# Symmetrised thresholded similarity update of tokens, then a top-two expert layer

A Trainium2 kernel in raw Bass, and a series of changes to it. Each change is traced through the code, then its result is given.

The kernel builds a 512 by 512 similarity per batch on the tensor engine, finds a threshold per row with a counting search shared by the scalar and vector engines, and adds the masked sigmoid matrix and its transpose to a scaled and shifted copy of x. It then normalises each token row, scores eight experts and scatters the row to `routed` with two indirect DMAs per 128-token tile from the gpsimd queue. A loop over the experts then loads blocks of 128 rows, runs a gated two-layer network with operands split into high and low parts, and accumulates the result into `out` by DMA. Each engine has its own program, and explicit counting semaphores order all sharing between engines. Many buffers are views of `work`, `raw` and `S`, and the tensors allocated after `part1.close()` take over the space released there.

## The inputs

The reference program's inputs, by name, type and shape:

~~~text
x: float32 [4, 512, 512]
ctx_512: float32 [4, 512, 128]
g_xattn: float32 [1]
g_ffn: float32 [1]
L0_xattn_Wq: float32 [128, 128]
L0_xattn_Wk: float32 [128, 128]
L0_xattn_gamma_raw: float32 []
L0_ffn_gate_w: float32 [8, 512]
L0_ffn_w1: float32 [8, 1024, 512]
L0_ffn_w2: float32 [8, 512, 1024]
L0_ffn_w3: float32 [8, 1024, 512]
~~~

## The kernel

This version passes the check below. Parts that the changes do not touch are left out, as marked.

~~~python
from contextlib import ExitStack
import concourse.bass as bass
from concourse import mybir
F32 = mybir.dt.float32
F32R = mybir.dt.float32r
BF16 = mybir.dt.bfloat16
I8 = mybir.dt.int8
I32 = mybir.dt.int32
U32 = mybir.dt.uint32
ALU = mybir.AluOpType
ACT = mybir.ActivationFunctionType
AX = mybir.AxisListType
P = 128
B, N, D = 4, 512, 512
TOKENS = B * N
TB = N // P
TILES = B * TB
HALF = TILES // 2
KTH = int(N * 0.3)
SIM_SCALE = 1.0 / (32.0 ** 0.5 * 4.0)
EPS = 1e-5
XBUFS = 3
EARLY = 2
E, I = 8, 1024
DC = D // P
IC = I // P
COLS = 512
REGION = TOKENS + P
META = D
ROW = D + E + 1
GROUPS, OPS, OPW = 3, 4, 1024
SEARCH = 4
ON_VECTOR = 2
WINDOW = 8
AIM = KTH - (WINDOW + 1) / 2
ON_POOL = 10
BIG = 3.0e38
W2_BY_ACT = 2
MOST_BLOCKS = 2 * TOKENS // P + E
def build(nc, x, ctxT, wqT, wkT, gateT, weights, gains, out):
    routed = nc.dram_tensor("routed", (E * REGION, ROW), F32).ap()
# ... lines 42 to 45 left out
    with stack:
        def sb(name, shape, dt=F32, on=stack):
            return on.enter_context(nc.sbuf_tensor(name, shape, dt))
        def sem(name):
            return stack.enter_context(nc.semaphore(name))
# ... lines 51 to 65 left out
        S = sb("S", [P, TILES, N], F32, part1)
# ... lines 67 to 99 left out
        settled = sb("settled", [P, 1], F32, part1)
        settled_i = sb("settled_i", [P, 1], I32, part1)
        max8 = sb("max8", [P, 8], F32, part1)
        ln_stats = sb("ln_stats", [P, TB, 6], F32, part1)
# ... lines 104 to 107 left out
        ln_s = sb("ln_s", [P, B, TB], F32, part1)
        ln_o = sb("ln_o", [P, 2, B, TB], F32, part1)
        score = sb("score", [P, TB, E], F32, part1)
        best = sb("best", [P, TB, 8], F32, part1)
        best_at = sb("best_at", [P, TB, 8], U32, part1)
        best_f = sb("best_f", [P, TB, 2], F32, part1)
        lead = sb("lead", [P, TB, 2], F32, part1)
        share = sb("share", [P, TB, 2], F32, part1)
        expert_no = sb("expert_no", [P, TB, 2, E], F32, part1)
        chosen = sb("chosen", [P, TB, 2, E], F32, part1)
        weighed = sb("weighed", [P, TB, 2, E], F32, part1)
        mask = sb("mask", [P, TB, E], BF16, part1)
        before = sb("before", [P, B + 1, E], BF16, part1)
        mask_sum = sb("mask_sum", [P, E], F32, part1)
        region_row = sb("region_row", [P, TB, E], F32, part1)
        place = sb("place", [P, TB, E], F32, part1)
        place_of = sb("place_of", [P, TB, 2, E], F32, part1)
        place_f = sb("place_f", [P, TB, 2], F32, part1)
        place_i = sb("place_i", [P, B, TB, 2], I32, part1)
        token_no = sb("token_no", [P, TILES], I32, part1)
        blk_i = sb("blk_i", [P, E], I32, part1)
        blk_j = sb("blk_j", [P, E], I32, part1)
        blk_f = sb("blk_f", [P, E], F32, part1)
        blk_1 = sb("blk_1", [P, E], F32, part1)
        table_f = sb("table_f", [P, 5 * E], F32, part1)
        part1.close()
        xtile = sb("xtile", [P, ROW])
        xT_hi = sb("xT_hi", [P, DC, P], F32R)
        xT_lo = sb("xT_lo", [P, DC, P], F32R)
        hT_hi = sb("hT_hi", [P, 2, COLS], F32R)
        hT_lo = sb("hT_lo", [P, 2, COLS], F32R)
        act_g = sb("act_g", [P, 2, COLS])
        h = sb("h", [P, 2, COLS])
        y = sb("y", [P, D])
        w_hi.append(sb("w2_hi", [P, OPS, OPW], F32R))
        w_lo.append(sb("w2_lo", [P, OPS, OPW], F32R))
        ctx_sb = work[:, 0:2048].rearrange("p (b n) -> p b n", b=B)
        QT, KT = ([work[:, first + 512 * k:first + 512 * (k + 1)] for k in range(2)] for first in (3072, 4096))
        flags = [work[:, 3072 + 256 * k:3328 + 256 * k].bitcast(BF16) for k in range(ON_VECTOR)]
        signs = [work[:, 3840 + 128 * k:3968 + 128 * k].bitcast(I8) for k in range(2 * (HALF - ON_VECTOR))]
        masked = [work[:, N * k:N * (k + 1)] for k in range(ON_POOL + 4)]
        below = [raw[:, 2, TB * D + 128 * k:TB * D + 128 * (k + 1)].bitcast(I8) for k in range(TILES)]
        left_over = masked[0]
        A = [work[:, 2048 * k:2048 * (k + 1)].rearrange("p (i n) -> p i n", i=TB) for k in range(2)]
        S_flat = S[:, :, :].rearrange("p t n -> p (t n)")
        rows = [rows_own] + [part[:, at:at + TB * ROW].rearrange("p (i n) -> p i n", i=TB)
                             for part, at in ((work, 4096), (S_flat, 0), (S_flat, TB * ROW))]
        xfT = [work[:, 4096 + TB * ROW + D * k:4096 + TB * ROW + D * (k + 1)] for k in range(2)]
        xb = [xb_own[:, k, :, :] for k in range(XBUFS - 1)] + [raw[:, 2, 0:TB * D].rearrange("p (i n) -> p i n", i=TB)]
        bank = [stack.enter_context(nc.psum_tensor(f"bank{k}", [P, COLS], F32)) for k in range(8)]
        GATE, UP, Y_BANK, X_BANK = (0, 2), (1, 3), 7, 6
        H_BANK = (4, 5)
        scores_ps = bank[6][:, 0:TB * E].rearrange("p (i e) -> p i e", e=E)
        rank_ps = bank[7][:, 0:TB * E].rearrange("p (i e) -> p i e", e=E)
        total_ps = bank[0][:, 0:E]
        settled_ps = bank[6][0:1, 64:65]
        wqk_in, gate_in, gain_in_s = sem("wqk_in"), sem("gate_in"), sem("gain_in_s")
        ctx_in = [sem(f"ctx_in{b}") for b in range(B)]
        x_in = [sem(f"x_in{k}") for k in range(XBUFS)]
        raw_in = [sem(f"raw_in{q}") for q in range(GROUPS)]
        raw_in_0 = [sem(f"raw_in_0_{q}") for q in range(GROUPS)]
        consts = sem("consts")
        qk_mm, qk_out, sim_mm, sim_out = sem("qk_mm"), sem("qk_out"), sem("sim_mm"), sem("sim_out")
        sim_moments, sd_set = sem("sim_moments"), sem("sd_set")
        probe_set = [sem("probe_set0"), sem("probe_set1")]
# ... lines 173 to 178 left out
        ln1_set, ln2_set, pads_in = sem("ln1_set"), sem("ln2_set"), sem("pads_in")
        sig_set, A_set, AA_mm, x1_set = sem("sig_set"), sem("A_set"), sem("AA_mm"), sem("x1_set")
        x1_stored = [sem(f"x1_stored{k}") for k in range(XBUFS)]
        rows_set, xfT_mm, xfT_out, scores_mm = sem("rows_set"), sem("xfT_mm"), sem("xfT_out"), sem("scores_mm")
        lead_set, share_set, mask_set, rank_mm = sem("lead_set"), sem("share_set"), sem("mask_set"), sem("rank_mm")
# ... lines 184 to 194 left out
        def entry(eng, row, e, least, most):
            return eng.value_load(table[0:1, bass.ds(e + row * E, 1)], min_val=least, max_val=most)
        def blocks(eng, e):
            first = entry(eng, 0, e, 0, MOST_BLOCKS - 1)
            end = entry(eng, 1, e, 1, MOST_BLOCKS)
            return eng.Fori(first, end)
        block = stack.enter_context(nc.Block())
        @block.sync
        def _(sp):
# ... lines 204 to 207 left out
            for b in range(XBUFS):
                sp.dma_start(xb[b][:, :, :], x_tiles[b]).then_inc(x_in[b], 16)
            sp.dma_start(gate_w[:, :, :], gateT).then_inc(gate_in, 16)
            for q in range(2):
                sp.dma_start(raw[:, q, :], w_groups[0, q]).then_inc(raw_in_0[q], 16)
            for b in range(B):
                k = b % XBUFS
                sp.wait_ge(x1_set, TB * (b + 1))
                sp.dma_start(out_tiles[b], xb[k][:, :, :]).then_inc(x1_stored[k], 16)
                if b + XBUFS < B:
                    sp.wait_ge(x1_stored[k], 16)
                    sp.wait_ge(rows_set, b + 1)
                    sp.dma_start(xb[k][:, :, :], x_tiles[b + XBUFS]).then_inc(x_in[k], 16)
            sp.wait_ge(x1_stored[XBUFS - 1], 16)
            sp.wait_ge(routed_in[XBUFS - 1], 16 * 2 * TB)
            sp.dma_start(raw[:, 2, :], w_groups[0, 2]).then_inc(raw_in_0[2], 16)
            sp.wait_ge(table_set, 1)
            with sp.Fori(0, E) as e:
                at = entry(sp, 4, e, 0, E * REGION - P)
                sp.dma_start(routed[bass.ds(at, P), :], pad[:, :]).then_inc(pads_in, 16)
                sp.wait_ge(pads_in, e * 16 + 16)
                for b in range(B):
                    sp.wait_ge(routed_in[b], 16 * 2 * TB)
                first = entry(sp, 0, e, 0, MOST_BLOCKS - 1)
                some = entry(sp, 3, e, 1, REGION // P)
                with sp.Fori(0, some) as j:
                    sp.wait_ge(xtile_free, first + j + 1)
                    sp.dma_start(xtile[:, :], routed[bass.ds(e * REGION + j * P, P), :]).then_inc(xtile_in, 16)
            end = sp.value_load(table[0:1, 2 * E - 1:2 * E], min_val=1, max_val=MOST_BLOCKS)
            sp.wait_ge(xtile_free, end + 1)
            sp.dma_start(xtile[:, :], routed[0:P, :]).then_inc(xtile_in, 16)
        @block.gpsimd
        def _(pool):
# ... lines 241 to 268 left out
            def then(instruction):
                steps[0] += 1
                instruction.then_inc(pool_step, 1)
                pool.wait_ge(pool_step, steps[0])
            def scales(k, b, stats, done):
                pool.wait_ge(stats, b + 1)
                then(nc.gpsimd.tensor_scalar(ln_v[:, k, b, :], ln_mv[:, k, b, :, 1], EPS, 1.0, ALU.add, ALU.mult))
                then(nc.gpsimd.tensor_tensor(ln_r[:, k, b, :], ln_v[:, k, b, :], rsqrt_pow[:, :], ALU.pow))
                then(nc.gpsimd.tensor_tensor(ln_m[:, k, b, :], ln_r[:, k, b, :], ln_mv[:, k, b, :, 0], ALU.mult))
                if k == 0:
                    nc.gpsimd.tensor_scalar(ln_s[:, b, :], ln_r[:, k, b, :], c1, 1.0, ALU.mult, ALU.add)
                nc.gpsimd.tensor_scalar(ln_o[:, k, b, :], ln_m[:, k, b, :], neg_c1 if k == 0 else -1.0, 1.0,
                                        ALU.mult, ALU.mult).then_inc(done, 1)
            def route(b):
                pool.wait_ge(place_set, b + 1)
                for i in range(TB):
                    for k in range(2):
                        nc.gpsimd.indirect_dma_start(
                            routed, bass.IndirectOffsetOnAxis(ap=place_i[:, b, i, k:k + 1], axis=0),
                            rows[b][:, i, :], None, bounds_check=E * REGION - 1, oob_is_err=True,
                        ).then_inc(routed_in[b], 16)
            pool.wait_ge(gains_set, 1)
            for b in range(EARLY):
                scales(0, b, ln1_stats, ln1_set)
                pool.drain()
                for i in range(TB):
                    nc.gpsimd.tensor_scalar(xb[b][:, i, :], xb[b][:, i, :], ln_s[:, b, i:i + 1],
                                            ln_o[:, 0, b, i:i + 1], ALU.mult, ALU.add).then_inc(base_set, 1)
            for n in range(ON_POOL):
                pool.wait_ge(flagged, n + 1)
                nc.gpsimd.tensor_tensor(masked[n], masked[n], S[:, TILES - ON_POOL + n, :], ALU.add).then_inc(masked_pool, 1)
            for q in range(2):
                for j in range(OPS):
                    pool.wait_ge(hi_set[q], j + 1)
                    nc.gpsimd.tensor_tensor(w_lo[q][:, j, :], raw[:, q, j * OPW:(j + 1) * OPW], w_hi[q][:, j, :].bitcast(F32),
                                            ALU.subtract).then_inc(lo_set[q], 1)
            scales(0, 2, ln1_stats, ln1_set)
            scales(1, 0, ln2_stats, ln2_set)
# ... lines 307 to 316 left out
            for k in range(XBUFS):
                pool.wait_ge(x1_stored[k], 16 * len(range(k, B, XBUFS)))
            def add_blocks(e):
                with blocks(pool, e) as g:
                    pool.wait_ge(y_set, g + 1)
                    nc.gpsimd.tensor_tensor(y_row[:, :], token_out[:, :], no_shift[:, :], ALU.add)
                    pool.drain()
                    nc.gpsimd.indirect_dma_start(
                        out, bass.IndirectOffsetOnAxis(ap=y_row[:, 0:1], axis=0), y[:, :], None,
                        bounds_check=TOKENS + P - 1, oob_is_err=True, compute_op=ALU.add,
                    ).then_inc(y_added, 16)
            def split_w2(e):
                pool.wait_ge(raw_in[2], e * 16 + 16)
                nc.gpsimd.tensor_tensor(arrived[:, :], no_shift[:, :], no_shift[:, :], ALU.add)
                for j in range(OPS):
                    if j >= W2_BY_ACT:
                        nc.gpsimd.tensor_scalar(w_hi[2][:, j, :], raw[:, 2, j * OPW:(j + 1) * OPW], 1.0, 1.0, ALU.mult, ALU.mult).then_inc(hi_set[2], 1)
                    pool.wait_ge(hi_set[2], e * OPS + OPS + j + 1)
                    nc.gpsimd.tensor_tensor(w_lo[2][:, j, :], raw[:, 2, j * OPW:(j + 1) * OPW], w_hi[2][:, j, :].bitcast(F32),
                                            ALU.subtract).then_inc(lo_set[2], 1)
            with pool.Fori(0, E - 1) as e:
                for q in range(GROUPS):
                    pool.wait_ge(lo_set[q], OPS * e + OPS)
                    pool.dma_start(raw[:, q, :], w_groups[bass.ds(e + 1, 1), q, :, :].squeeze(0)).then_inc(raw_in[q], 16)
                add_blocks(e)
                split_w2(e)
# ... lines 343 to 346 left out
        def _(pe):
            pe.wait_ge(wqk_in, 32)
            def project(b):
                pe.wait_ge(ctx_in[b], 16)
                nc.tensor.matmul(bank[4 + b % 2 * 2][:, :], wq[:, :], ctx_sb[:, b, :], start=True, stop=True)
                nc.tensor.matmul(bank[5 + b % 2 * 2][:, :], wk[:, :], ctx_sb[:, b, :], start=True, stop=True).then_inc(qk_mm, 1)
            project(0)
            project(1)
            for b in range(B):
                pe.wait_ge(qk_out, b + 1)
                for i in range(TB):
                    if b > 0:
                        pe.wait_ge(sim_out, TB * (b - 1) + i + 1)
                    nc.tensor.matmul(bank[i][:, :], QT[b % 2][:, i * P:(i + 1) * P], KT[b % 2], start=True, stop=True).then_inc(sim_mm, 1)
                if b + 2 < B:
                    project(b + 2)
            pe.wait_ge(settled_set, 1)
            pe.wait_ge(consts, 1)
            nc.tensor.matmul(settled_ps, ones_f[:, :], settled[:, :], start=True, stop=True).then_inc(settled_mm, 1)
            def add_transposed(b, tiles):
                At = A[b % 2]
                pe.wait_ge(A_set, b + 1)
                for i in tiles:
                    if b > 0:
                        pe.wait_ge(x1_set, TB * (b - 1) + i + 1)
                    nc.tensor.matmul(bank[i][:, :], ident[:, :], At[:, i, :], start=True, stop=False)
                    for j in range(TB):
                        last = nc.tensor.matmul(bank[i][:, j * P:(j + 1) * P], At[:, j, i * P:(i + 1) * P],
                                                ident[:, :], start=False, stop=(j == TB - 1))
                    last.then_inc(AA_mm, 1)
            def scores(b):
                pe.wait_ge(rows_set, b + 1)
                if b == 0:
                    pe.wait_ge(gate_in, 16)
                def transpose_tile(i):
                    if TB * b + i >= 2:
                        pe.wait_ge(xfT_out, TB * b + i - 1)
                    for c in range(DC):
                        last = nc.tensor.transpose(bank[4 + i % 2][:, c * P:(c + 1) * P], rows[b][:, i, c * P:(c + 1) * P], ident[:, :])
                    last.then_inc(xfT_mm, 1)
                transpose_tile(0)
                for i in range(TB):
                    if i + 1 < TB:
                        transpose_tile(i + 1)
                    pe.wait_ge(xfT_out, TB * b + i + 1)
                    for c in range(DC):
                        last = nc.tensor.matmul(scores_ps[:, i, :], xfT[i % 2][:, c * P:(c + 1) * P], gate_w[:, c, :],
                                                start=(c == 0), stop=(c == DC - 1))
                    last.then_inc(scores_mm, 1)
            def ranks(b):
                pe.wait_ge(mask_set, b + 1)
                for i in range(TB):
                    nc.tensor.matmul(rank_ps[:, i, :], upper[:, :], mask[:, i, :], start=True, stop=False)
                    for j in range(i):
                        nc.tensor.matmul(rank_ps[:, i, :], ones_b[:, :], mask[:, j, :], start=False, stop=False)
                    last = nc.tensor.matmul(rank_ps[:, i, :], ones_b[:, :], before[:, b, :], start=False, stop=True)
                last.then_inc(rank_mm, 1)
            add_transposed(0, range(TB))
            add_transposed(1, range(TB))
# ... lines 406 to 413 left out
            ranks(B - 1)
            nc.tensor.matmul(total_ps, ones_b[:, :], before[:, B, :], start=True, stop=True).then_inc(total_mm, 1)
            def three(out_ap, hi, lo, hi_w, lo_w, start, stop):
                nc.tensor.matmul(out_ap, hi, hi_w, start=start, stop=False)
                nc.tensor.matmul(out_ap, lo, hi_w, start=False, stop=False)
                return nc.tensor.matmul(out_ap, hi, lo_w, start=False, stop=stop)
            def transpose_x(n):
                pe.wait_ge(xtile_in, n * 16)
                for c in range(DC):
                    last = nc.tensor.transpose(bank[X_BANK][:, c * P:(c + 1) * P], xtile[:, c * P:(c + 1) * P], ident[:, :])
                last.then_inc(xT_mm, 1)
            def first_layer(s, which, c):
                into = (GATE if which == 0 else UP)[s]
                cols = slice(which * COLS, (which + 1) * COLS)
                last = three(bank[into][:, :], xT_hi[:, c, :], xT_lo[:, c, :], w_hi[s][:, c, cols], w_lo[s][:, c, cols],
                             c == 0, c == DC - 1)
                if c == DC - 1:
                    last.then_inc((gate_mm if which == 0 else up_mm)[s], 1)
            def transpose_h(s):
                for c in range(DC):
                    last = nc.tensor.transpose(bank[H_BANK[s]][:, c * P:(c + 1) * P], h[:, s, c * P:(c + 1) * P], ident[:, :])
                last.then_inc(hT_mm[s], 1)
            def second_layer(chunks):
                for k in chunks:
                    s, cols = k // DC, slice(k % DC * P, (k % DC + 1) * P)
                    w_cols = slice(k % 2 * COLS, (k % 2 + 1) * COLS)
                    last = three(bank[Y_BANK][:, :], hT_hi[:, s, cols], hT_lo[:, s, cols], w_hi[2][:, k // 2, w_cols],
                                 w_lo[2][:, k // 2, w_cols], k == 0, k == IC - 1)
                return last
# ... lines 443 to 480 left out
        def _(act):
# ... lines 482 to 487 left out
            def projected(b):
                act.wait_ge(qk_mm, b + 1)
                if b >= 2:
                    act.wait_ge(sim_mm, TB * (b - 1))
                nc.scalar.activation(QT[b % 2], bank[4 + b % 2 * 2][:, :], ACT.Copy)
                nc.scalar.activation(KT[b % 2], bank[5 + b % 2 * 2][:, :], ACT.Copy).then_inc(qk_out, 1)
            projected(0)
            projected(1)
            for b in range(B):
                for i in range(TB):
                    act.wait_ge(sim_mm, b * TB + i + 1)
                    nc.scalar.activation(S[:, b * TB + i, :], bank[i][:, :], ACT.Copy).then_inc(sim_out, 1)
                if b + 2 < B:
                    projected(b + 2)
            with act.Fori(0, SEARCH) as k:
                for half in range(2):
                    act.wait_ge(probe_set[half], k + 1)
                    for n in range(ON_VECTOR, HALF):
                        t = half * HALF + n
                        last = nc.scalar.activation(signs[half * (HALF - ON_VECTOR) + n - ON_VECTOR], S[:, t, :], ACT.Sign, bias=probe[:, t, 0:1], scale=-1.0,
                                                    accum_out=act_sum[:, t:t + 1])
                    last.then_inc(act_counted[half], 1)
            act.wait_ge(probe_final, 1)
            def count_masked(t, at, turn):
                return nc.scalar.activation(below[turn], at, ACT.Sign,
                                            bias=small[:, 6:7], scale=1.0, accum_out=act_sum[:, t:t + 1])
            def split_high(q, steps):
                for j in steps:
                    nc.scalar.activation(w_hi[q][:, j, :], raw[:, q, j * OPW:(j + 1) * OPW], ACT.Copy).then_inc(hi_set[q], 1)
            turn = 0
            act.wait_ge(raw_in_0[0], 16)
            for n in range(max(ON_POOL, TILES - ON_POOL)):
                if n < TILES - ON_POOL:
                    act.wait_ge(masked_own, n + 1)
                    last = count_masked(n, masked[ON_POOL + n % 4], turn).then_inc(own_counted, 1)
                    turn += 1
                if n < ON_POOL:
                    act.wait_ge(masked_pool, n + 1)
                    last = count_masked(TILES - ON_POOL + n, masked[n], turn)
                    turn += 1
                if n < OPS:
                    split_high(0, [n])
            last.then_inc(all_counted, 1)
            def sigmoids(b):
                if b >= 2:
                    act.wait_ge(AA_mm, TB * (b - 1))
                act.wait_ge(thr_set, 1)
                nc.scalar.activation(A[b % 2], S[:, b * TB:(b + 1) * TB, :], ACT.Sigmoid, scale=SIM_SCALE).then_inc(sig_set, 1)
            def xfT_copies(b):
                for i in range(TB):
                    act.wait_ge(xfT_mm, TB * b + i + 1)
                    if TB * b + i >= 2:
                        act.wait_ge(scores_mm, TB * b + i - 1)
                    nc.scalar.activation(xfT[i % 2], bank[4 + i % 2][:, :], ACT.Copy).then_inc(xfT_out, 1)
            def normal_rows(b):
                act.wait_ge(ln2_set, b + 1)
                if b >= 2:
                    act.wait_ge(A_set, b)
                for i in range(TB):
                    last = nc.scalar.activation(rows[b][:, i, 0:D], xb[b % XBUFS][:, i, :], ACT.Identity,
                                                bias=ln_o[:, 1, b, i:i + 1], scale=ln_r[:, 1, b, i:i + 1])
                last.then_inc(rows_set, 1)
            def late_base(b):
                act.wait_ge(ln1_set, b + 1)
                for i in range(TB):
                    nc.scalar.activation(xb[b % XBUFS][:, i, :], xb[b % XBUFS][:, i, :], ACT.Identity,
                                         bias=ln_o[:, 0, b, i:i + 1], scale=ln_s[:, b, i:i + 1]).then_inc(base_set, 1)
            def shares(b):
                act.wait_ge(lead_set, b + 1)
                nc.scalar.activation(share[:, :, :], lead[:, :, :], ACT.Sigmoid).then_inc(share_set, 1)
            sigmoids(0)
            sigmoids(1)
            act.wait_ge(raw_in_0[1], 16)
            split_high(1, range(OPS))
            sigmoids(2)
            normal_rows(0)
            xfT_copies(0)
            for b in range(1, B):
                if b + 2 < B:
                    sigmoids(b + 2)
                shares(b - 1)
                normal_rows(b)
                xfT_copies(b)
                if b == 1:
                    late_base(2)
                    late_base(3)
            shares(B - 1)
            nc.scalar.preload_act_table(ACT.Silu)
            act.wait_ge(total_mm, 1)
            act.wait_ge(routed_in[1], 16 * 2 * TB)
            act.wait_ge(raw_in_0[2], 16)
            split_high(2, range(OPS))
            def x_high(n):
                act.wait_ge(xT_mm, n)
                nc.scalar.activation(xT_hi[:, :, :], bank[X_BANK][:, :].rearrange("p (c n) -> p c n", c=DC), ACT.Copy).then_inc(xhi_set, 1)
            def silu(s, nth):
                act.wait_ge(gate_mm[s], nth)
                nc.scalar.activation(act_g[:, s, :], bank[GATE[s]][:, :], ACT.Silu).then_inc(silu_set[s], 1)
            def h_high(s, nth):
                act.wait_ge(hT_mm[s], nth)
                nc.scalar.activation(hT_hi[:, s, :], bank[H_BANK[s]][:, :], ACT.Copy).then_inc(hhi_set[s], 1)
            act.wait_ge(table_set, 1)
            x_high(1)
            with act.Fori(0, E) as e:
                change = entry(act, 2, e, 0, 1 << 20)
                arrived = act.snap(e * 16 + 16)
                with blocks(act, e) as g:
                    nth = act.snap(g + 1)
# ... lines 596 to 614 left out
        def _(dve):
            V = nc.vector
            def stats(k, b, done):
                for i in range(TB):
                    V.bn_stats(ln_stats[:, i, :], xb[b % XBUFS][:, i, :])
                dve.drain()
                for i in range(TB):
                    last = V.bn_aggr(ln_mv[:, k, b, i, :], ln_stats[:, i, :])
                last.then_inc(done, 1)
                dve.drain()
            def x_stats(b):
                dve.wait_ge(x_in[b % XBUFS], 16 * (b // XBUFS + 1))
                stats(0, b, ln1_stats)
            V.memset(low[:, :, 1], 360.0)
            V.memset(high[:, :, 1], 20.0)
            def first_probes(half):
                ts = slice(half * HALF, (half + 1) * HALF)
                dve.wait_ge(sd_set, half + 1)
                V.scalar_tensor_tensor(probe[:, ts, 0], sim_sd[:, ts], 0.5, sim_mv[:, ts, 0], ALU.mult, ALU.add).then_inc(probe_set[half], 1)
                V.scalar_tensor_tensor(low[:, ts, 0], sim_sd[:, ts], -0.66, sim_mv[:, ts, 0], ALU.mult, ALU.add)
                V.scalar_tensor_tensor(high[:, ts, 0], sim_sd[:, ts], 1.54, sim_mv[:, ts, 0], ALU.mult, ALU.add)
            for b in range(B):
# ... lines 637 to 639 left out
                if b % 2 == 1:
                    dve.drain()
                    for t in range(TB * (b - 1), TB * (b + 1)):
                        last = V.bn_aggr(sim_mv[:, t, :], sim_stats[:, t // TB, t % TB, :])
                    last.then_inc(sim_moments, 1)
                if b == 1:
                    x_stats(0)
# ... lines 647 to 655 left out
            dve.drain()
            V.tensor_scalar(neg_c1, c1, -1.0, None, ALU.mult).then_inc(gains_set, 1)
            with dve.Fori(0, SEARCH) as k:
                for half in range(2):
# ... lines 660 to 695 left out
            def flag(place, t):
                return V.tensor_scalar(masked[place], S[:, t, :], probe[:, t, 0:1], -BIG, ALU.is_ge, ALU.mult)
            def add_own(t):
                V.tensor_tensor(masked[ON_POOL + t % 4], masked[ON_POOL + t % 4], S[:, t, :], ALU.add).then_inc(masked_own, 1)
            def top_pool(n):
                dve.wait_ge(masked_pool, n + 1)
                V.max(top8[:, own + n, :], masked[n])
# ... lines 703 to 725 left out
            dve.drain()
            V.tensor_reduce(settled[:, :], pick[:, :, :], AX.XY, ALU.add).then_inc(settled_set, 1)
            dve.drain()
            V.tensor_tensor(pick[:, :, :], pick[:, :, :], top8[:, :, :], ALU.mult)
# ... lines 730 to 753 left out
            def mask_A(b):
                dve.wait_ge(sig_set, b + 1)
                for i in range(TB):
                    t = b * TB + i
                    last = V.scalar_tensor_tensor(A[b % 2][:, i, :], S[:, t, :], thr[:, t:t + 1], A[b % 2][:, i, :],
                                                  ALU.is_ge, ALU.mult)
                last.then_inc(A_set, 1)
            def x1(b):
                for i in range(TB):
                    dve.wait_ge(AA_mm, TB * b + i + 1)
                    dve.wait_ge(base_set, TB * b + i + 1)
                    V.scalar_tensor_tensor(xb[b % XBUFS][:, i, :], bank[i][:, :], c2, xb[b % XBUFS][:, i, :],
                                           ALU.mult, ALU.add).then_inc(x1_set, 1)
                dve.drain()
                stats(1, b, ln2_stats)
            def choose(b):
# ... lines 770 to 775 left out
                for i in range(TB):
                    V.max_index(best_at[:, i, :], best[:, i, :], score[:, i, :])
                V.tensor_tensor(lead[:, :, 0], best[:, :, 0], best[:, :, 1], ALU.subtract)
                V.tensor_tensor(lead[:, :, 1], best[:, :, 1], best[:, :, 0], ALU.subtract).then_inc(lead_set, 1)
                dve.drain()
                V.tensor_copy(best_f[:, :, :], best_at[:, :, 0:2])
                dve.drain()
                V.tensor_tensor(chosen[:, :, :, :], expert_no[:, :, :, :], best_f[:, :, :].unsqueeze(3).to_broadcast([P, TB, 2, E]), ALU.is_equal)
                dve.drain()
                V.tensor_tensor(mask[:, :, :], chosen[:, :, 0, :], chosen[:, :, 1, :], ALU.add)
                V.tensor_reduce(mask_sum[:, :], chosen[:, :, :, :].rearrange("p i k e -> p e (i k)"), AX.X, ALU.add)
                dve.drain()
                V.tensor_tensor(before[:, b + 1, :], before[:, b, :], mask_sum[:, :], ALU.add).then_inc(mask_set, 1)
                dve.wait_ge(share_set, b + 1)
                V.tensor_scalar(share[:, :, :], share[:, :, :], tanh_f, None, ALU.mult)
                dve.drain()
                V.tensor_tensor(weighed[:, :, :, :], chosen[:, :, :, :], share[:, :, :].unsqueeze(3).to_broadcast([P, TB, 2, E]), ALU.mult)
                dve.drain()
                V.tensor_tensor(rows[b][:, :, META:META + E], weighed[:, :, 0, :], weighed[:, :, 1, :], ALU.add)
                V.tensor_copy(rows[b][:, :, ROW - 1].bitcast(I32), token_no[:, b * TB:(b + 1) * TB])
                dve.wait_ge(rank_mm, b + 1)
                V.tensor_tensor(place[:, :, :], rank_ps, region_row[:, :, :], ALU.add)
                dve.drain()
                V.tensor_tensor(place_of[:, :, :, :], chosen[:, :, :, :], place[:, :, :].unsqueeze(2).to_broadcast([P, TB, 2, E]), ALU.mult)
                dve.drain()
                V.tensor_reduce(place_f[:, :, :], place_of[:, :, :, :], AX.X, ALU.add)
                dve.drain()
                V.tensor_copy(place_i[:, b, :, :], place_f[:, :, :]).then_inc(place_set, 1)
            def split_low(q, n, steps):
                for j in steps:
                    dve.wait_ge(hi_set[q], (n - 1) * OPS + j + 1)
                    V.tensor_tensor(w_lo[q][:, j, :], raw[:, q, j * OPW:(j + 1) * OPW], w_hi[q][:, j, :].bitcast(F32),
                                    ALU.subtract).then_inc(lo_set[q], 1)
            mask_A(0)
            mask_A(1)
            x_stats(2)
            x1(0)
            mask_A(2)
            x1(1)
            choose(0)
            x_stats(3)
            mask_A(3)
            for b in range(2, B):
                x1(b)
                choose(b - 1)
            choose(B - 1)
            dve.wait_ge(total_mm, 1)
            V.tensor_tensor(table_f[:, 4 * E:5 * E], total_ps, region_row[:, 0, :], ALU.add)
            V.tensor_scalar(blk_f[:, :], total_ps, float(P - 1), None, ALU.add)
            dve.drain()
            V.tensor_copy(blk_i[:, :], blk_f[:, :])
# ... lines 827 to 845 left out
            def x_low(n):
                dve.wait_ge(xhi_set, n)
                V.tensor_copy(meta_next[:, :], xtile[:, META:META + E])
                V.tensor_copy(token_next[:, :], xtile[:, ROW - 1:ROW].bitcast(I32)).then_inc(xtile_free, 1)
                V.tensor_tensor(xT_lo[:, :, :], bank[X_BANK][:, :].rearrange("p (c n) -> p c n", c=DC), xT_hi[:, :, :].bitcast(F32),
                                ALU.subtract).then_inc(xT_set, 1)
            def take_meta():
                dve.drain()
                V.tensor_copy(meta_now[:, :], meta_next[:, :])
                V.tensor_copy(token_now[:, :], token_next[:, :])
                dve.drain()
            def product(s, nth):
                dve.wait_ge(silu_set[s], nth)
                dve.wait_ge(up_mm[s], nth)
                V.tensor_tensor(h[:, s, :], bank[UP[s]][:, :], act_g[:, s, :], ALU.mult).then_inc(h_set[s], 1)
            def h_low(s, nth):
                dve.wait_ge(hhi_set[s], nth)
                V.tensor_tensor(hT_lo[:, s, :], bank[H_BANK[s]][:, :], hT_hi[:, s, :].bitcast(F32), ALU.subtract).then_inc(hT_set[s], 1)
            x_low(1)
            take_meta()
            split_low(2, 1, range(OPS))
            with dve.Fori(0, E) as e:
                change = entry(dve, 2, e, 0, 1 << 20)
                after = dve.snap(e + 2)
                with blocks(dve, e) as g:
# ... lines 871 to 881 left out
                    dve.wait_ge(y_added, g * 16 + 16)
                    V.tensor_scalar(y[:, :], bank[Y_BANK][:, :], meta_now[:, bass.ds(e, 1)], None, ALU.mult).then_inc(y_out, 1)
                    V.tensor_copy(token_out[:, :], token_now[:, :]).then_inc(y_set, 1)
                    take_meta()
# ... lines 886 to 891 left out
def kernel(x, ctx_512, g_xattn, g_ffn, L0_xattn_Wq, L0_xattn_Wk, L0_xattn_gamma_raw, L0_ffn_gate_w,
# ... lines 893 to 896 left out
    def plain(a):
        return np.ascontiguousarray(np.asarray(a))
# ... lines 899 to 911 left out
    aps = [nc.dram_tensor(k, a.shape, mybir.dt.from_np(a.dtype), kind="ExternalInput").ap() for k, a in arrays.items()]
    out = nc.dram_tensor("out", (TOKENS + P, D), F32, kind="ExternalOutput").ap()
# ... lines 914 to 917 left out
~~~

## The check

Each version is built for the chip and then run in the instruction-level simulator with its race detector on. The run must end, and the outputs must be finite and agree with the reference within bounds. A version can fail by a data race (a PSUM bank conflict among them), a semaphore race, a deadlock, NaN or inf, wrong values, a read of memory that it has not written, or a refusal by the build. The simulator fills memory that was never written with NaN and refuses most reads of bytes that still belong to an earlier tile.

## Change 1, to the kernel above

~~~diff
--- before.py
+++ after.py
@@ -284,7 +284,7 @@
                 for i in range(TB):
                     for k in range(2):
                         nc.gpsimd.indirect_dma_start(
-                            routed, bass.IndirectOffsetOnAxis(ap=place_i[:, b, i, k:k + 1], axis=0),
+                            routed, bass.IndirectOffsetOnAxis(ap=place_i[:, b % 2, i, k:k + 1], axis=0),
                             rows[b][:, i, :], None, bounds_check=E * REGION - 1, oob_is_err=True,
                         ).then_inc(routed_in[b], 16)
             pool.wait_ge(gains_set, 1)
~~~

The change makes route(b) take its scatter offsets from place_i[:, b % 2] instead of place_i[:, b]. Two things are to be checked: whether the wait on place_set orders the offset read after the write of the slot that is read, and whether that slot holds, for every b, the places that choose(b) computed for the tokens in rows[b].

`choose(b)` writes `place_i[:, b, :, :]` and raises `place_set` to b + 1. `route(b)` waits for that count before its eight DMAs. `route(2)` now reads slot 0, written before the count reached 1, so waiting for 3 covers that write. The offset read is ordered.

Slot 0, however, holds the places of the tokens in `rows[0]`. `route(0)` has already issued its scatters of `rows[0]` to those rows of `routed`. `route(2)` sends `rows[2]` to the same rows, index by index, and `route(3)` likewise repeats the rows of `route(1)`.

Both are writes by DMA. The Trainium skill's DMA page says that a later descriptor, even on the same engine and queue, does not wait for an earlier one's write; only the full completion count does. `route(2)` itself waits on `place_set`, and the printed wait on `routed_in[0]` stands in the sync engine's expert loop, behind `table_set`. So two unordered writes hit the same rows of `routed`. The second fault, that the places of batches 2 and 3 stay unfilled, would show only when `xtile` is loaded from them, which comes later. The version races on `routed`.

Verdict: it fails with a data race.

Result: the version failed with a data race.

~~~text
RaceCondition: Single-core race (core 0)
WRITE(routed) without proper synchronization with prior op WRITE(routed) that updates routed_in0 to 16, but this WRITE only waited on routed_in0 >= 0. Both are SDMA packets (numbered per (queue, engine) ring, over the whole run, in the order their producers registered them): prior is packet #1 on SWDGE queue 0 (qPoolDynamic) engine 0; current is packet #17 on SWDGE queue 0 (qPoolDynamic) engine 0: same ring (engine 0), but no packet from #1 up to (not including) #17 carries DMB or WB, and a bit on the later packet itself orders nothing before it. Remedy: DMB or WB on the earlier packet (or one [cut]
[cut]
~~~

## Change 2, to the kernel above

~~~diff
--- before.py
+++ after.py
@@ -123,7 +123,7 @@
         place = sb("place", [P, TB, E], F32, part1)
         place_of = sb("place_of", [P, TB, 2, E], F32, part1)
         place_f = sb("place_f", [P, TB, 2], F32, part1)
-        place_i = sb("place_i", [P, B, TB, 2], I32, part1)
+        place_i = sb("place_i", [P, 2, TB, 2], I32, part1)
         token_no = sb("token_no", [P, TILES], I32, part1)
         blk_i = sb("blk_i", [P, E], I32, part1)
         blk_j = sb("blk_j", [P, E], I32, part1)
@@ -149,9 +149,7 @@
         below = [raw[:, 2, TB * D + 128 * k:TB * D + 128 * (k + 1)].bitcast(I8) for k in range(TILES)]
         left_over = masked[0]
         A = [work[:, 2048 * k:2048 * (k + 1)].rearrange("p (i n) -> p i n", i=TB) for k in range(2)]
-        S_flat = S[:, :, :].rearrange("p t n -> p (t n)")
-        rows = [rows_own] + [part[:, at:at + TB * ROW].rearrange("p (i n) -> p i n", i=TB)
-                             for part, at in ((work, 4096), (S_flat, 0), (S_flat, TB * ROW))]
+        rows = [rows_own, work[:, 4096:4096 + TB * ROW].rearrange("p (i n) -> p i n", i=TB)]
         xfT = [work[:, 4096 + TB * ROW + D * k:4096 + TB * ROW + D * (k + 1)] for k in range(2)]
         xb = [xb_own[:, k, :, :] for k in range(XBUFS - 1)] + [raw[:, 2, 0:TB * D].rearrange("p (i n) -> p i n", i=TB)]
         bank = [stack.enter_context(nc.psum_tensor(f"bank{k}", [P, COLS], F32)) for k in range(8)]
@@ -284,8 +282,8 @@
                 for i in range(TB):
                     for k in range(2):
                         nc.gpsimd.indirect_dma_start(
-                            routed, bass.IndirectOffsetOnAxis(ap=place_i[:, b, i, k:k + 1], axis=0),
-                            rows[b][:, i, :], None, bounds_check=E * REGION - 1, oob_is_err=True,
+                            routed, bass.IndirectOffsetOnAxis(ap=place_i[:, b % 2, i, k:k + 1], axis=0),
+                            rows[b % 2][:, i, :], None, bounds_check=E * REGION - 1, oob_is_err=True,
                         ).then_inc(routed_in[b], 16)
             pool.wait_ge(gains_set, 1)
             for b in range(EARLY):
@@ -382,7 +380,7 @@
                     if TB * b + i >= 2:
                         pe.wait_ge(xfT_out, TB * b + i - 1)
                     for c in range(DC):
-                        last = nc.tensor.transpose(bank[4 + i % 2][:, c * P:(c + 1) * P], rows[b][:, i, c * P:(c + 1) * P], ident[:, :])
+                        last = nc.tensor.transpose(bank[4 + i % 2][:, c * P:(c + 1) * P], rows[b % 2][:, i, c * P:(c + 1) * P], ident[:, :])
                     last.then_inc(xfT_mm, 1)
                 transpose_tile(0)
                 for i in range(TB):
@@ -542,9 +540,9 @@
             def normal_rows(b):
                 act.wait_ge(ln2_set, b + 1)
                 if b >= 2:
-                    act.wait_ge(A_set, b)
-                for i in range(TB):
-                    last = nc.scalar.activation(rows[b][:, i, 0:D], xb[b % XBUFS][:, i, :], ACT.Identity,
+                    act.wait_ge(routed_in[b - 2], 16 * 2 * TB)
+                for i in range(TB):
+                    last = nc.scalar.activation(rows[b % 2][:, i, 0:D], xb[b % XBUFS][:, i, :], ACT.Identity,
                                                 bias=ln_o[:, 1, b, i:i + 1], scale=ln_r[:, 1, b, i:i + 1])
                 last.then_inc(rows_set, 1)
             def late_base(b):
@@ -562,6 +560,7 @@
             sigmoids(2)
             normal_rows(0)
             xfT_copies(0)
+            late_base(2)
             for b in range(1, B):
                 if b + 2 < B:
                     sigmoids(b + 2)
@@ -569,12 +568,10 @@
                 normal_rows(b)
                 xfT_copies(b)
                 if b == 1:
-                    late_base(2)
                     late_base(3)
             shares(B - 1)
             nc.scalar.preload_act_table(ACT.Silu)
             act.wait_ge(total_mm, 1)
-            act.wait_ge(routed_in[1], 16 * 2 * TB)
             act.wait_ge(raw_in_0[2], 16)
             split_high(2, range(OPS))
             def x_high(n):
@@ -791,8 +788,8 @@
                 dve.drain()
                 V.tensor_tensor(weighed[:, :, :, :], chosen[:, :, :, :], share[:, :, :].unsqueeze(3).to_broadcast([P, TB, 2, E]), ALU.mult)
                 dve.drain()
-                V.tensor_tensor(rows[b][:, :, META:META + E], weighed[:, :, 0, :], weighed[:, :, 1, :], ALU.add)
-                V.tensor_copy(rows[b][:, :, ROW - 1].bitcast(I32), token_no[:, b * TB:(b + 1) * TB])
+                V.tensor_tensor(rows[b % 2][:, :, META:META + E], weighed[:, :, 0, :], weighed[:, :, 1, :], ALU.add)
+                V.tensor_copy(rows[b % 2][:, :, ROW - 1].bitcast(I32), token_no[:, b * TB:(b + 1) * TB])
                 dve.wait_ge(rank_mm, b + 1)
                 V.tensor_tensor(place[:, :, :], rank_ps, region_row[:, :, :], ALU.add)
                 dve.drain()
@@ -800,7 +797,7 @@
                 dve.drain()
                 V.tensor_reduce(place_f[:, :, :], place_of[:, :, :, :], AX.X, ALU.add)
                 dve.drain()
-                V.tensor_copy(place_i[:, b, :, :], place_f[:, :, :]).then_inc(place_set, 1)
+                V.tensor_copy(place_i[:, b % 2, :, :], place_f[:, :, :]).then_inc(place_set, 1)
             def split_low(q, n, steps):
                 for j in steps:
                     dve.wait_ge(hi_set[q], (n - 1) * OPS + j + 1)
~~~

The change keeps rows and place_i in two buffers each, makes normal_rows(b) wait on routed_in[b - 2], moves late_base(2) ahead of the loop and drops the later routed_in[1] wait. Two things are to be checked: whether every write into a reused rows or place_i buffer follows the completed scatters of batch b - 2, and whether each routed_in[b - 2] wait depends only on scalar-engine work issued before it.

`normal_rows(b)` writes columns 0 to D of `rows[b % 2]`. For b >= 2 it first waits for `routed_in[b - 2]` at 16 * 2 * TB = 128, which is all eight scatters of batch b - 2. The transposes that read the buffer are finished too, since `xfT_copies(b - 2)` waited for their `xfT_mm` counts earlier in the scalar program. `choose(b)` writes the `META` columns and the `place_i` slot after `dve.wait_ge(share_set, b + 1)`. `shares(b)` follows `normal_rows(b)` in the scalar program, so these writes also come after the scatters.

`routed_in[0]` needs `choose(0)`, whose `share_set` of 1 comes from `shares(0)` in trip 1, before `normal_rows(2)` in trip 2. `routed_in[1]` needs `choose(1)`. That follows `x1(2)`, whose `base_set` of 12 is the pool's 8 plus 4 from `late_base(2)` ahead of the loop, and it needs `shares(1)` in trip 2, before `normal_rows(3)`. `late_base(2)` itself waits for `ln1_set` at 3, set by `scales(0, 2, ...)`, ahead of the `scales(1, 0, ...)` that `normal_rows(0)` awaited.

The dropped wait on `routed_in[1]` repeats what `normal_rows(3)` already waited for. The replaced wait on `A_set` is not needed for `rows` any more, since neither buffer is a part of `S`, which `mask_A` reads, or overlaps `A`.

Verdict: it passes the check.

Result: the version passed the check.

## Change 3, to the kernel above

~~~diff
--- before.py
+++ after.py
@@ -569,7 +569,6 @@
                 normal_rows(b)
                 xfT_copies(b)
                 if b == 1:
-                    late_base(2)
                     late_base(3)
             shares(B - 1)
             nc.scalar.preload_act_table(ACT.Silu)
~~~

The change removes the call of late_base(2) from the scalar engine's batch loop and keeps late_base(3). Two things are to be checked: whether base_set still reaches every count that x1(2) and x1(3) wait for, and whether xb[2] holds batch 2 scaled by ln_s and shifted by ln_o when x1(2) adds to it.

`base_set` gets EARLY * TB = 8 increments from the pool's first loop and TB = 4 from each call of `late_base`. With `late_base(3)` alone left, the total is 12. `x1(b)` waits for `TB * b + i + 1`: 9 to 12 for b = 2 and 13 to 16 for b = 3. The counts meant for batch 3 release `x1(2)`, and its successor needs a 13th that no remaining call adds.

The vector engine stops at the first tile of `x1(3)`. `choose(2)` stands behind it, so `lead_set` stays at 2, and the scalar engine parks in `shares(2)`, which wants 3. The pool's `scales` for batch 3 wants `ln2_stats` at 4, which follows `x1(3)`. `ranks(2)` wants `mask_set` at 3, from `choose(2)`. The sync engine wants `x1_set` at 16 and has 12. Every engine waits on the vector engine, and it waits on an exhausted count.

The second place fails as well: `xb[2]` was never scaled or shifted when `x1(2)` added to it. Those wrong values would matter only in a run that ends, and this one deadlocks first.

Verdict: it deadlocks.

Result: the version deadlocked.

~~~text
DeadlockException: Deadlock detected!
simulate(): machine quiescent with 39 timeline(s) still parked — deadlock:
  core 0 I-1299: parked on SemWait { wait: SyncWait { sync_type: semaphore, id: 155, ant_name: Some("lead_set"), wait_mode: sem_ge_imm, wait_value: Some(3), wait_reg: None }, receive_overhead_ns: 8 }
  core 0 I-1301: parked on DeviceAcquire { device: Engine { engine: Activation, component: WAIT_STAGE }, role: OTHER, parts: DeviceParts { mask: 65535, mode: 0 } }
  core 0 I-1899: parked on SemWait { wait: SyncWait { sync_type: semaphore, id: 140, ant_name: Some("base_set"), wait_mode: sem_ge_imm, wait_value: Some(13), wait_reg: None }, receive_overhead_ns: 7 }
  core 0 I-1901: parked on DeviceAcquire { device: Engine { engine: DVE, component: WAIT_STAGE }, role: OTHER, parts: DeviceParts { mask: 65535, mode: 0 } }
[cut]
~~~
